# Pool engine's token-gather schedule: spreading one expert's weight split over more groups, and pacing three groups that carry no split

A Trainium2 kernel in raw Bass, reviewed for correctness before it was run.

## The reference

~~~python
import numpy as np
import jax
import jax.numpy as jnp
def _softmax(x, axis=-1):
    return jax.nn.softmax(x, axis=axis)
def _gelu(x):
    return jax.nn.gelu(x, approximate=True)
def _silu(x):
    return jax.nn.silu(x)
def _sigmoid(x):
    return jax.nn.sigmoid(x)
def _layernorm(x, axis=-1, eps=1e-05):
    m = jnp.mean(x, axis=axis, keepdims=True)
    v = jnp.var(x, axis=axis, keepdims=True)
    return (x - m) / jnp.sqrt(v + eps)
def _scatter_add(tgt, idx, src, axis=0):
    return tgt.at[idx].add(src)
def _segment_sum(src, seg, n):
    return jax.ops.segment_sum(src, seg, n)
kernel_name = 'mk_seq_postln_d2_jaxref_r4_d4237e'
def setup_inputs(seed: int=0):
    np.random.seed(seed)
    _w = jnp.asarray
    def _L0_attn_setup():
        import jax, jax.numpy as jnp
        import numpy as np
        import math
        B, N, D, H, G = (4, 512, 256, 16, 512)
        HD = D // H
        MAX_SEQ = 512
        STRIDE = (G - 1) / max(MAX_SEQ - 1, 1)
        def _forward(x, Wqkvg, bqkvg, wave_frequency, wave_damping, wave_phase, field_coupling, Wout, bout):
            b, n, d = x.shape
            qkvg = x @ Wqkvg.T + bqkvg
            q, k, v, gate_raw = jnp.split(qkvg, 4, axis=-1)
            to_heads = lambda t: t.reshape(b, n, H, HD).transpose(0, 2, 1, 3)
            q, k, v = (to_heads(q), to_heads(k), to_heads(v))
            seq_pos = jnp.arange(n, dtype=jnp.float32)
            field_pos = jnp.clip(seq_pos * STRIDE, 0.0, G - 2)
            idx_lo = jnp.clip(field_pos.astype(jnp.int32), 0, G - 2)
            idx_hi = idx_lo + 1
            frac = jnp.clip(field_pos - idx_lo.astype(jnp.float32), 0.0, 1.0)
            w_lo = (1.0 - frac)[None, None, :, None]
            w_hi = frac[None, None, :, None]
            q_feat = jax.nn.elu(q) + 1.0
            k_feat = jax.nn.elu(k) + 1.0
            deposit = k_feat * v
            field = jnp.zeros((b, H, G, HD), deposit.dtype)
            field = field.at[:, :, idx_lo, :].add(deposit * w_lo)
            field = field.at[:, :, idx_hi, :].add(deposit * w_hi)
            t = jnp.arange(G, dtype=jnp.float32)
            alpha = jax.nn.softplus(wave_damping)[:, None]
            omega = wave_frequency[:, None]
            phi = wave_phase[:, None]
            kernels = jnp.exp(-alpha * t[None, :]) * jnp.cos(omega * t[None, :] + phi)
            kernels = kernels / jnp.clip(jnp.sum(jnp.abs(kernels), axis=1, keepdims=True), 1e-08)
            kernel_fft = jnp.fft.rfft(kernels, n=2 * G, axis=-1)
            field_fft = jnp.fft.rfft(field, n=2 * G, axis=2)
            convolved = jnp.fft.irfft(field_fft * kernel_fft[None, :, :, None], n=2 * G, axis=2)[:, :, :G, :]
            coupling = jax.nn.softmax(field_coupling, axis=-1)
            field_c = jnp.einsum('ij,bjgd->bigd', coupling, convolved)
            gathered = field_c[:, :, idx_lo, :] * w_lo + field_c[:, :, idx_hi, :] * w_hi
            wave_output = q_feat * gathered
            gate = jax.nn.sigmoid(gate_raw).reshape(b, n, H, HD).transpose(0, 2, 1, 3)
            output = (wave_output * gate).transpose(0, 2, 1, 3).reshape(b, n, d)
            return output @ Wout.T + bout
        key = jax.random.key(seed)
        ks = jax.random.split(key, 5)
        x = jax.random.normal(ks[0], (B, N, D), jnp.float32)
        Wqkvg = jax.random.normal(ks[1], (4 * D, D), jnp.float32) * 0.02
        Wqkvg = Wqkvg.at[3 * D:].set(0.0)
        bqkvg = jnp.concatenate([jnp.zeros(3 * D, jnp.float32), jnp.full((D,), 2.0, jnp.float32)])
        wave_frequency = jnp.linspace(0.3, 4.0, H, dtype=jnp.float32)
        wave_damping = jnp.linspace(-3.0, 0.5, H, dtype=jnp.float32)
        wave_phase = jnp.linspace(0.0, math.pi, H, dtype=jnp.float32)
        field_coupling = jnp.eye(H, dtype=jnp.float32) + jax.random.normal(ks[2], (H, H), jnp.float32) * 0.01
        Wout = jax.random.normal(ks[3], (D, D), jnp.float32) * 0.02
        bout = jnp.zeros(D, jnp.float32)
        return dict(x=x, Wqkvg=Wqkvg, bqkvg=bqkvg, wave_frequency=wave_frequency, wave_damping=wave_damping, wave_phase=wave_phase, field_coupling=field_coupling, Wout=Wout, bout=bout)
    _L0_attn_in = _L0_attn_setup()
    def _L0_ffn_setup():
        import jax, jax.numpy as jnp
        import numpy as np
        BLOCK = 16
        _GRID = jnp.array([0.0, 0.5, 1.0, 1.5, 2.0, 3.0, 4.0, 6.0], dtype=jnp.float32)
        _MID = jnp.array([0.25, 0.75, 1.25, 1.75, 2.5, 3.5, 5.0], dtype=jnp.float32)
        def fp4_quant_dequant(x):
            shape = x.shape
            xb = x.reshape(shape[:-1] + (shape[-1] // BLOCK, BLOCK))
            scale = jnp.max(jnp.abs(xb), axis=-1, keepdims=True) / 6.0
            scale = jnp.maximum(scale, jnp.float32(1e-12))
            xn = xb / scale
            idx = jnp.searchsorted(_MID, jnp.abs(xn))
            q = _GRID[idx] * jnp.sign(xn) * scale
            return q.reshape(shape)
        def fp4_linear(x, w):
            xq = fp4_quant_dequant(x)
            wq = fp4_quant_dequant(w)
            return jnp.einsum('bsk,nk->bsn', xq, wq)
        key = jax.random.key(seed)
        k1, k2, k3, k4 = jax.random.split(key, 4)
        H, I = (256, 704)
        x = jax.random.normal(k1, (4, 1024, H), dtype=jnp.float32)
        w_gate = jax.random.normal(k2, (I, H), dtype=jnp.float32) * 0.02
        w_up = jax.random.normal(k3, (I, H), dtype=jnp.float32) * 0.02
        w_down = jax.random.normal(k4, (H, I), dtype=jnp.float32) * 0.02
        return {'x': x, 'w_gate': w_gate, 'w_up': w_up, 'w_down': w_down}
    _L0_ffn_in = _L0_ffn_setup()
    def _L1_attn_setup():
        import jax, jax.numpy as jnp
        import numpy as np
        B, N, DIM_IN, DIM_INNER, DIM_OUT, WINDOW = (4, 1024, 256, 256, 256, 128)
        key = jax.random.key(seed)
        k1, k2, k3, k4 = jax.random.split(key, 4)
        x = jax.random.normal(k1, (B, N, DIM_IN), dtype=jnp.float32)
        w_qkv = jax.random.normal(k2, (DIM_IN, 3 * DIM_INNER), dtype=jnp.float32) / np.sqrt(DIM_IN)
        w_out = jax.random.normal(k3, (DIM_INNER, DIM_OUT), dtype=jnp.float32) / np.sqrt(DIM_INNER)
        b_out = jax.random.normal(k4, (DIM_OUT,), dtype=jnp.float32) * 0.01
        return {'x': x, 'w_qkv': w_qkv, 'w_out': w_out, 'b_out': b_out}
    _L1_attn_in = _L1_attn_setup()
    def _L1_ffn_setup():
        import jax, jax.numpy as jnp
        import numpy as np
        TOP_K = 2
        EPS = 1e-20
        key = jax.random.key(seed)
        ks = jax.random.split(key, 8)
        B, S, H, E, D = (4, 512, 256, 8, 512)
        s = 0.02
        return {'x': jax.random.normal(ks[0], (B, S, H), dtype=jnp.float32), 'Wr': jax.random.normal(ks[1], (H, E), dtype=jnp.float32) * s, 'Wg': jax.random.normal(ks[2], (E, H, D), dtype=jnp.float32) * s, 'Wu': jax.random.normal(ks[3], (E, H, D), dtype=jnp.float32) * s, 'Wd': jax.random.normal(ks[4], (E, D, H), dtype=jnp.float32) * s, 'Sg': jax.random.normal(ks[5], (H, D), dtype=jnp.float32) * s, 'Su': jax.random.normal(ks[6], (H, D), dtype=jnp.float32) * s, 'Sd': jax.random.normal(ks[7], (D, H), dtype=jnp.float32) * s}
    _L1_ffn_in = _L1_ffn_setup()
    _d = {'L0_attn_x': _L0_attn_in['x'], 'L0_attn_Wqkvg': _L0_attn_in['Wqkvg'], 'L0_attn_bqkvg': _L0_attn_in['bqkvg'], 'L0_attn_wave_frequency': _L0_attn_in['wave_frequency'], 'L0_attn_wave_damping': _L0_attn_in['wave_damping'], 'L0_attn_wave_phase': _L0_attn_in['wave_phase'], 'L0_attn_field_coupling': _L0_attn_in['field_coupling'], 'L0_attn_Wout': _L0_attn_in['Wout'], 'L0_attn_bout': _L0_attn_in['bout'], 'L0_ffn_w_gate': _L0_ffn_in['w_gate'], 'L0_ffn_w_up': _L0_ffn_in['w_up'], 'L0_ffn_w_down': _L0_ffn_in['w_down'], 'L1_attn_w_qkv': _L1_attn_in['w_qkv'], 'L1_attn_w_out': _L1_attn_in['w_out'], 'L1_attn_b_out': _L1_attn_in['b_out'], 'L1_ffn_Wr': _L1_ffn_in['Wr'], 'L1_ffn_Wg': _L1_ffn_in['Wg'], 'L1_ffn_Wu': _L1_ffn_in['Wu'], 'L1_ffn_Wd': _L1_ffn_in['Wd'], 'L1_ffn_Sg': _L1_ffn_in['Sg'], 'L1_ffn_Su': _L1_ffn_in['Su'], 'L1_ffn_Sd': _L1_ffn_in['Sd']}
    _x0 = _d['L0_attn_x']
    _d['L0_attn_x'] = jax.random.normal(jax.random.fold_in(jax.random.key(seed), 1), (4, 1024, 256), dtype=_x0.dtype)
    del _x0
    return _d
def reference(L0_attn_x, L0_attn_Wqkvg, L0_attn_bqkvg, L0_attn_wave_frequency, L0_attn_wave_damping, L0_attn_wave_phase, L0_attn_field_coupling, L0_attn_Wout, L0_attn_bout, L0_ffn_w_gate, L0_ffn_w_up, L0_ffn_w_down, L1_attn_w_qkv, L1_attn_w_out, L1_attn_b_out, L1_ffn_Wr, L1_ffn_Wg, L1_ffn_Wu, L1_ffn_Wd, L1_ffn_Sg, L1_ffn_Su, L1_ffn_Sd):
    def _L0_attn_ref(x, Wqkvg, bqkvg, wave_frequency, wave_damping, wave_phase, field_coupling, Wout, bout):
        import jax, jax.numpy as jnp
        import numpy as np
        import math
        B, N, D, H, G = (4, 512, 256, 16, 512)
        HD = D // H
        MAX_SEQ = 512
        STRIDE = (G - 1) / max(MAX_SEQ - 1, 1)
        def _forward(x, Wqkvg, bqkvg, wave_frequency, wave_damping, wave_phase, field_coupling, Wout, bout):
            b, n, d = x.shape
            qkvg = x @ Wqkvg.T + bqkvg
            q, k, v, gate_raw = jnp.split(qkvg, 4, axis=-1)
            to_heads = lambda t: t.reshape(b, n, H, HD).transpose(0, 2, 1, 3)
            q, k, v = (to_heads(q), to_heads(k), to_heads(v))
            seq_pos = jnp.arange(n, dtype=jnp.float32)
            field_pos = jnp.clip(seq_pos * STRIDE, 0.0, G - 2)
            idx_lo = jnp.clip(field_pos.astype(jnp.int32), 0, G - 2)
            idx_hi = idx_lo + 1
            frac = jnp.clip(field_pos - idx_lo.astype(jnp.float32), 0.0, 1.0)
            w_lo = (1.0 - frac)[None, None, :, None]
            w_hi = frac[None, None, :, None]
            q_feat = jax.nn.elu(q) + 1.0
            k_feat = jax.nn.elu(k) + 1.0
            deposit = k_feat * v
            field = jnp.zeros((b, H, G, HD), deposit.dtype)
            field = field.at[:, :, idx_lo, :].add(deposit * w_lo)
            field = field.at[:, :, idx_hi, :].add(deposit * w_hi)
            t = jnp.arange(G, dtype=jnp.float32)
            alpha = jax.nn.softplus(wave_damping)[:, None]
            omega = wave_frequency[:, None]
            phi = wave_phase[:, None]
            kernels = jnp.exp(-alpha * t[None, :]) * jnp.cos(omega * t[None, :] + phi)
            kernels = kernels / jnp.clip(jnp.sum(jnp.abs(kernels), axis=1, keepdims=True), 1e-08)
            kernel_fft = jnp.fft.rfft(kernels, n=2 * G, axis=-1)
            field_fft = jnp.fft.rfft(field, n=2 * G, axis=2)
            convolved = jnp.fft.irfft(field_fft * kernel_fft[None, :, :, None], n=2 * G, axis=2)[:, :, :G, :]
            coupling = jax.nn.softmax(field_coupling, axis=-1)
            field_c = jnp.einsum('ij,bjgd->bigd', coupling, convolved)
            gathered = field_c[:, :, idx_lo, :] * w_lo + field_c[:, :, idx_hi, :] * w_hi
            wave_output = q_feat * gathered
            gate = jax.nn.sigmoid(gate_raw).reshape(b, n, H, HD).transpose(0, 2, 1, 3)
            output = (wave_output * gate).transpose(0, 2, 1, 3).reshape(b, n, d)
            return output @ Wout.T + bout
        return _forward(x, Wqkvg, bqkvg, wave_frequency, wave_damping, wave_phase, field_coupling, Wout, bout)
    def _L0_ffn_ref(x, w_gate, w_up, w_down):
        import jax, jax.numpy as jnp
        import numpy as np
        BLOCK = 16
        _GRID = jnp.array([0.0, 0.5, 1.0, 1.5, 2.0, 3.0, 4.0, 6.0], dtype=jnp.float32)
        _MID = jnp.array([0.25, 0.75, 1.25, 1.75, 2.5, 3.5, 5.0], dtype=jnp.float32)
        def fp4_quant_dequant(x):
            shape = x.shape
            xb = x.reshape(shape[:-1] + (shape[-1] // BLOCK, BLOCK))
            scale = jnp.max(jnp.abs(xb), axis=-1, keepdims=True) / 6.0
            scale = jnp.maximum(scale, jnp.float32(1e-12))
            xn = xb / scale
            idx = jnp.searchsorted(_MID, jnp.abs(xn))
            q = _GRID[idx] * jnp.sign(xn) * scale
            return q.reshape(shape)
        def fp4_linear(x, w):
            xq = fp4_quant_dequant(x)
            wq = fp4_quant_dequant(w)
            return jnp.einsum('bsk,nk->bsn', xq, wq)
        gate = fp4_linear(x, w_gate)
        y = fp4_linear(x, w_up)
        h = jax.nn.silu(gate) * y
        return fp4_linear(h, w_down)
    def _L1_attn_ref(x, w_qkv, w_out, b_out):
        import jax, jax.numpy as jnp
        import numpy as np
        B, N, DIM_IN, DIM_INNER, DIM_OUT, WINDOW = (4, 1024, 256, 256, 256, 128)
        b, n, _ = x.shape
        w = WINDOW
        scale = DIM_INNER ** (-0.5)
        qkv = jnp.einsum('bnd,de->bne', x, w_qkv)
        q, k, v = jnp.split(qkv, 3, axis=-1)
        nw = n // w
        win = lambda t: t.reshape(b, nw, w, DIM_INNER)
        q, k, v = (win(q), win(k), win(v))
        kp = jnp.pad(k, ((0, 0), (1, 0), (0, 0), (0, 0)))
        k2 = jnp.concatenate([kp[:, :-1], kp[:, 1:]], axis=2)
        v2 = k2
        sim = jnp.einsum('bwid,bwjd->bwij', q, k2) * scale
        i, j = (w, 2 * w)
        mask = jnp.triu(jnp.ones((i, j), dtype=bool), j - i + 1)
        mask_value = -jnp.finfo(sim.dtype).max
        sim = jnp.where(mask[None, None], mask_value, sim)
        attn = jax.nn.softmax(sim, axis=-1)
        out = jnp.einsum('bwij,bwjd->bwid', attn, v2)
        out = out.reshape(b, n, DIM_INNER)[:, :n]
        return jnp.einsum('bnd,de->bne', out, w_out) + b_out
    def _L1_ffn_ref(x, Wr, Wg, Wu, Wd, Sg, Su, Sd):
        import jax, jax.numpy as jnp
        import numpy as np
        TOP_K = 2
        EPS = 1e-20
        B, S, H = x.shape
        T = B * S
        xt = x.reshape(T, H)
        scores = jax.nn.softmax(xt @ Wr, axis=-1)
        topk_w, topk_idx = jax.lax.top_k(scores, TOP_K)
        topk_w = topk_w / (topk_w.sum(axis=-1, keepdims=True) + EPS)
        g = jax.nn.silu(jnp.einsum('th,ehd->etd', xt, Wg))
        u = jnp.einsum('th,ehd->etd', xt, Wu)
        out_all = jnp.einsum('etd,edh->eth', g * u, Wd)
        tok = jnp.arange(T)[:, None]
        gathered = out_all[topk_idx, tok, :]
        out = jnp.sum(gathered * topk_w[..., None], axis=1).reshape(B, S, H)
        shared = jax.nn.silu(x @ Sg) * (x @ Su) @ Sd
        return out + shared
    x = L0_attn_x
    x = _layernorm(x + _L0_attn_ref(x, L0_attn_Wqkvg, L0_attn_bqkvg, L0_attn_wave_frequency, L0_attn_wave_damping, L0_attn_wave_phase, L0_attn_field_coupling, L0_attn_Wout, L0_attn_bout), axis=-1)
    x = _layernorm(x + _L0_ffn_ref(x, L0_ffn_w_gate, L0_ffn_w_up, L0_ffn_w_down), axis=-1)
    x = _layernorm(x + _L1_attn_ref(x, L1_attn_w_qkv, L1_attn_w_out, L1_attn_b_out), axis=-1)
    x = _layernorm(x + _L1_ffn_ref(x, L1_ffn_Wr, L1_ffn_Wg, L1_ffn_Wu, L1_ffn_Wd, L1_ffn_Sg, L1_ffn_Su, L1_ffn_Sd), axis=-1)
    return x
_drawn_inputs = setup_inputs
def setup_inputs(seed=0):
    import zlib
    import numpy as np
    out = dict(_drawn_inputs(seed))
    spreads = {'L0_attn_bout': (0.0, 0.1)}
    factors = {'L1_attn_b_out': 6.247,
     'L1_ffn_Wr': 3.867,
     'L1_ffn_Wg': 3.368,
     'L1_ffn_Wu': 3.339,
     'L1_ffn_Wd': 3.336,
     'L1_ffn_Sg': 3.046,
     'L1_ffn_Su': 3.006,
     'L1_ffn_Sd': 3.026}
    for name, (base, spread) in spreads.items():
        noise = np.random.default_rng([zlib.crc32(name.encode()), seed]).standard_normal(out[name].shape)
        drawn = base * np.exp(spread * noise) if base else spread * noise
        out[name] = jnp.asarray(drawn.astype(out[name].dtype))
    for name, factor in factors.items():
        out[name] = (out[name] * factor).astype(out[name].dtype)
    return out
~~~

## The kernel before

This version passed the check below.

Parts that the change does not touch are left out, as marked.

~~~python
import concourse.bass as bass
from concourse import mybir
from contextlib import ExitStack
F32 = mybir.dt.float32
F32R = mybir.dt.float32r
BF16, F16 = mybir.dt.bfloat16, mybir.dt.float16
U32, U16 = mybir.dt.uint32, mybir.dt.uint16
ALU = mybir.AluOpType
ACT = mybir.ActivationFunctionType
AX = mybir.AxisListType
P = 128
B, N, D = 4, 1024, 256
T = B * N
NT = T // P
TB = N // P
KD = D // P
NCH = T // 512
CH = 512
HEADS, G = 16, 512
HD = D // HEADS
LAST = G - 2
EPS = 1e-5
SCALE = D ** -0.5
TWO_PI = 6.2831850
ROUND = 12582912.0
C_ID, C_IOTA, C_CAUSAL, C_CHAN = 0, 128, 640, 896
C_HALF = 912
C_EPS = 920
C_TRI, C_ONE, C_DOWN = 928, 1056, 1184
C_TOKEN = 1192
C_END = 1224
FF = 704
FFP = 768
FT = FFP // P
E = 8
EH = 512
EW = 2 * KD * EH + EH // P * D
SLOT = 2 * EW
NE = 2 * NT + E - 1
TOKEN_0 = T // 2
DIRECT = 6
GROUPS = ((DIRECT, 8),) + tuple((i, min(i + 4, NE)) for i in range(8, NE, 4))
STAGES = 6
PARTS = 2 * (2 * KD * EH + EH // P * D) // (2 * D)
SLOTS = 3
AHEAD = 2
RX = 6
ORDER = ((0, 1, 6, 7, 4, 5, 2, 3), (4, 5, 2, 3, 0, 1, 6, 7))
COLUMN = (0, 1, 6, 7, 2, 3, 4, 5)
FEATURE = ((1, 5, 3), (3, 5, 1))
NP = NT // 2
EARLY_AT = 76 * 1024
TOP = 133 * 1024
BLK = 16
BELOW_ONE = 1 - 2.0 ** -24
MAGIC = 1.0625 * 2.0 ** 22
XB, HB = 2 * D // BLK, 2 * FF // BLK
def wait(eng, sem, n):
    if not isinstance(n, int) or n > 0:
        eng.wait_ge(sem, n)
def order(c):
    return (0, 1, 4, 5, 2, 3, 6, 7) if c == 2 else ORDER[c % 2]
def coupled(b):
    return 2 * (b + (b > 0))
def live(u, first, end):
    return not isinstance(u, int) or first <= u < end
def halves(c, h):
    return c // 2 * 3 + h if isinstance(c, int) else (c - h) + (c - h) // 2 + h
def build(nc, cst, xT, x, wqkvgT, wave_cols, bias_cols, coupling_rows, woutT, bout, wgu_rows, wd_rows, wqk_T, wo_rows, bo, wr, experts, out):
    ctx = ExitStack()
    with ctx:
# ... lines 72 to 80 left out
        def sem(name):
            return ctx.enter_context(nc.semaphore(name))
        arena = ctx.enter_context(nc.sbuf_tensor("arena", [P, 206 * 1024 // 4], F32))
        base = nc.sbuf_base - 206 * 1024
        PS = ctx.enter_context(nc.psum_tensor("PS", [P, 8, 512], F32))
        X = sb("X", [P, NT, D])
        C = sb("C", [P, C_END])
# ... lines 88 to 90 left out
        rstd = sb("rstd", [P, 8])
        zrow = sb("zrow", [P, D])
        kept = place["at"]
        XS = nc.dram_tensor("tokens_by_expert", [NE * P, D], F32).ap()
        XD = nc.dram_tensor("tokens", [T, D], F32).ap()
        XTD = nc.dram_tensor("tokens_transposed", [NCH, P, KD, CH], F32).ap()
        YS = nc.dram_tensor("expert_outputs", [NE * P, D], F32).ap()
# ... lines 98 to 104 left out
        MC = sb("MC", [P, KD, D])
        we = [sb("we_0", [P, 2 * FFP])]
        QG = sb("QG", [P, KD, 2, N])
        DEP = sb("DEP", [P, KD, CH])
# ... lines 109 to 111 left out
        Y = sb("Y", [P, KD, CH])
# ... lines 113 to 139 left out
        WD = sb("WD", [P, FT, D])
# ... lines 141 to 147 left out
        ffn_end = place["at"]
        place["at"] = kept
        place["at"] += 2 * 4 * 2 * FFP
        wrow = sb("wrow", [P, 2 * FFP])
        wsc, winv = sb("wsc", [P, 2 * FFP // BLK]), sb("winv", [P, 2 * FFP // BLK])
        wq1, wq2 = sb("wq1", [P, 2 * FFP]), sb("wq2", [P, 2 * FFP], BF16)
        assert place["at"] <= kept + 32 * 1024
        place["at"] = kept
        hs = sb("hs", [P, 2, FF])
        assert place["at"] <= kept + 4 * 4 * FFP
        place["at"] = ffn_end
        htf = sb("htf", [P, 2, FT, P])
        (ld_b, q_scaled, q_sized, q_grid, wq_b, wt, wt_hi, wt_lo, xq_n, xq_m, xq_a, xq_b, xt, xt_hi, xt_lo, gu, hs_done, hq_b, ht, ht_hi,
         down, b_sum, b_mv, b_rs, b_ln, up_) = (sem("b_" + n) for n in (
            "ld", "q_scaled", "q_sized", "q_grid", "wq_b", "wt", "wt_hi", "wt_lo", "xq_n", "xq_m", "xq_a", "xq_b", "xt", "xt_hi", "xt_lo",
            "gu", "hs_done", "hq_b", "ht", "ht_hi", "down", "sum", "mv", "rs", "ln", "up"))
        assert place["at"] <= kept + TOP
        place["at"] = kept + TOP
        rx = sb("rx", [P, RX, KD, CH])
        place["at"] = kept + TOP + 8 * 1024
        cw = sb("cw", [P, 3, KD, D])
        cwh, cwl = sb("cwh", [P, 3, KD, D], F32R), sb("cwl", [P, 3, KD, D], F32R)
        QKh, QKl = sb("QKh", [P, 2, KD, D], F32R), sb("QKl", [P, 2, KD, D], F32R)
        ob2 = sb("ob2", [P, D])
        place["at"] = kept
        XTh, XTl = sb("XTh", [P, 2, KD, P + CH], F32R), sb("XTl", [P, 2, KD, P + CH], F32R)
        YTh, YTl = sb("YTh", [P, 2, KD, CH], F32R), sb("YTl", [P, 2, KD, CH], F32R)
        Zh, Zl = sb("Zh", [P, 2, 5, D], F32R), sb("Zl", [P, 2, 5, D], F32R)
        cmv, crs, cnm = sb("cmv", [P, 2, 4, 2]), sb("crs", [P, 2, 4]), sb("cnm", [P, 2, 4])
        sc = sb("sc", [P, 4, D])
        sneg, ssum, sinv = (sb(n, [P, 4]) for n in ("sneg", "ssum", "sinv"))
        PTh, PTl = sb("PTh", [P, 4, D], F32R), sb("PTl", [P, 4, D], F32R)
        assert place["at"] <= kept + EARLY_AT
        (c_ld, c_whi, c_wlo, c_wp, c_xt, c_xhi, c_xlo, c_y, c_yhi, c_ylo, c_z, c_zhi, c_zlo, c_sim, c_max,
         c_exp, c_pt, c_phi, c_plo, c_pv, c_res, c_bias, c_mv, c_rs, c_ln) = (sem("c_" + n) for n in (
            "ld", "whi", "wlo", "wp", "xt", "xhi", "xlo", "y", "yhi", "ylo", "z", "zhi", "zlo", "sim", "max",
            "exp", "pt", "phi", "plo", "pv", "res", "bias", "mv", "rs", "ln"))
        place["at"] = kept + EARLY_AT
        place["at"] += 4 * SLOT
        SWh, SWl = sb("SWh", [P, EW], F32R), sb("SWl", [P, EW], F32R)
        shared_raw = nc.alloc_sbuf_tensor_at("shared_raw", [P, EW], F32, offset=base + place["at"] - 4 * EW)
        wrr = sb("wrr", [P, KD, P])
        pos = sb("pos", [P, 2, NT], mybir.dt.int32)
        token_of = sb("token_of", [P, NE], mybir.dt.int32)
        freed = sb("freed", [P, 4])
        gate = sb("gate", [P, 2, NT])
        of_tile = sb("of_tile", [P, NE + 1], mybir.dt.int32)
        cum_tiles = sb("cum_tiles", [P, E], mybir.dt.int32)
        xe = sb("xe", [P, 2, D])
        ye = sb("ye", [P, 2, D])
        assert place["at"] <= kept + TOP
        Hh, Hl = sb("Hh", [P, 4, CH], F32R), sb("Hl", [P, 4, CH], F32R)
        gs, hb = sb("gs", [P, 2, EH]), sb("hb", [P, 2, EH])
        wide_down = nc.alloc_sbuf_tensor_at("wide_down", [P, EH // P * D], F32, offset=base + place["at"] + 4 * 1024)
        inner = [nc.alloc_sbuf_tensor_at(f"inner{c}", [P, 4, CH], F32, offset=base + place["at"] - 8 * 1024 * (3 - c)) for c in range(AHEAD)]
        heh, hel = sb("heh", [P, 2, 4, P], F32R), sb("hel", [P, 2, 4, P], F32R)
        place["at"] = kept
        in_tile = sb("in_tile", [P, NT, 2, NE + 1], F16)
        inc_ = sb("inc_", [P, NT, E])
        tri, ones = sb("tri", [P, P], F32R), sb("ones", [P, P], F32R)
        rt = [sb(f"rt{i}", [P, NT]) for i in range(6)]
        r8 = [sb(f"r8{i}", [P, E]) for i in range(5)]
        assert place["at"] <= kept + 12 * 1024
        place["at"] = kept + TOP + 30112
        oh2, slot, tot, tmp = (sb(n, [P, NT, E]) for n in ("oh2", "slot", "tot", "tmp"))
        ohr = sb("ohr", [P, NT * E], F32R)
        place["at"] = kept + TOP + 30112
        xd = sb("xd", [P, DIRECT - 2, D])
        place["at"] = kept
        even_rows = sb("even_rows", [P, 2, 4, D])
        xeh, xel = sb("xeh", [P, 2, KD, P], F32R), sb("xel", [P, 2, KD, P], F32R)
        DTh, DTl = sb("DTh", [P, 2, KD, CH], F32R), sb("DTl", [P, 2, KD, CH], F32R)
        slot_at = place["at"]
        EWs = sb("EWs", [P, SLOTS * SLOT], F32R)
        raw_of = [nc.alloc_sbuf_tensor_at(f"raw_of{n}", [P, EW], F32, offset=base + slot_at + 4 * (n * SLOT + EW)) for n in range(SLOTS)]
        hi_of, lo_of = ([EWs[:, n * SLOT + i * EW:n * SLOT + (i + 1) * EW] for n in range(SLOTS)] for i in range(2))
        place["at"] = slot_at - 8 * 1024 - 16 * 1024 - 4 * 1024
        late_rows = sb("late_rows", [P, KD, CH])
        place["at"] = slot_at + 4 * SLOT
        in_row = sb("in_row", [P, NT, 2, P], F16)
        posf, tilef = sb("posf", [P, NT, 2]), sb("tilef", [P, NT, 2])
        tile_of, row_of = sb("tile_of", [P, NT, 2, 2], F16), sb("row_of", [P, NT, 2, 2], F16)
        bigt = sb("bigt", [P, NE + 1, E])
        past, third = sb("past", [P, NE + 1]), sb("third", [P, NE + 1])
        columns = sb("columns", [P, P], F16)
        sco, oh1 = sb("sco", [P, NT, E]), sb("oh1", [P, NT, E])
        tokens = sb("tokens", [P, NT, 4], F16)
        assert place["at"] <= slot_at + 8 * SLOT
        place["at"] = slot_at
        gathered = [sb(f"gathered{c}", [P, 2, 4, D]) for c in range(NCH)]
        mv4 = sb("mv4", [P, NCH, 4, 2])
# ... lines 239 to 274 left out
        BANK = (6, 4) + (6, 0) * ((NCH - 2) // 2)
        def down_parts(c, j):
            return 2 * AHEAD + 5 * (c - AHEAD) + (j + 1 if j < 3 else 5)
        TABLES = ((cosA, sinA, F2), (cosB, sinB, S2))
# ... lines 279 to 342 left out
        def _(act):
# ... lines 344 to 490 left out
            def step(u, par):
# ... lines 492 to 503 left out
                if live(u, 2, NP + 2):
                    h_high(2 * u - 4, 0)
                if isinstance(u, int) and (u == 0 or u == 2):
                    means(2 + u // 2)
                if live(u, 0, NP):
# ... lines 509 to 587 left out
            def step_chunk(c, h):
# ... lines 589 to 598 left out
                if live(c, -1, NCH - 1):
                    z_high(c + 1, 1 - h)
                if isinstance(c, int) and c == NCH - 1:
                    rows_copied(0)
                    rows_copied(1)
                if isinstance(c, int) and c == NCH:
                    for n in range(2, 5):
                        rows_copied(n)
# ... lines 607 to 634 left out
            for n in range(4 * AHEAD):
                act.wait_ge(d_gu, n + 1)
                wait(act, d_hb, n - 1)
                act.activation(gs[:, n % 2], PS[:, 2 + 2 * (n % 2)], ACT.Silu).then_inc(d_si, 1)
            def normalise(c, first, end):
                act.wait_ge(d_rs, c + 1)
                for i in range(first, end):
                    last_ = act.activation(X[:, 4 * c + i], X[:, 4 * c + i], ACT.Identity, scale=rstd4[:, c, i:i + 1], bias=nmr4[:, c, i:i + 1])
                last_.then_inc(d_ln, 1)
            def shared(c, chunks=((), (), (), ())):
                for j in range(4):
# ... lines 646 to 651 left out
                    act.activation(Hh[:, j], hb[:, j % 2], ACT.Copy).then_inc(d_hhi, 1)
                    if j == 0 and c < NCH - 1:
                        act.wait_ge(d_xlo, c + 1)
                        load_rows(c + 1)
                    if j == 2 and c < NCH - 1:
                        x_high_late(c + 1)
                    for piece in chunks[j]:
# ... lines 659 to 671 left out
            def rows(i, h):
                act.dma_start(xe[:, h], XS[bass.ds(i * P, P)]).then_inc(d_xe[h], 16)
            def tile(i, h, groups=None, first=False, final=False):
                if not first:
                    h_high_e(i - 1, 1 - h)
                silu_e(i, h)
                if not final:
                    x_high_e(i + 1, 1 - h)
                    if not isinstance(i, int) or DIRECT <= i + 3 < NE:
                        if groups is not None:
                            act.wait_ge(d_rows, 16 * groups)
                        rows(i + 3, 1 - h)
            x_high_e(0, 0)
            tile(0, 0, first=True)
            for i in range(1, 5):
                tile(i, i % 2, groups=1 if i == 3 else None)
            with act.Fori(0, NE // 4 - 2) as g:
                for i in range(5, 9):
                    tile(4 * g + i, i % 2, groups=g + 2 if i == 5 else None)
            act.wait_ge(d_rows, 16 * len(GROUPS))
            load_rows(AHEAD)
            for i in range(4 * (NE // 4) - 3, NE):
# ... lines 694 to 707 left out
        def _(pool):
            pool.memset(zrow[:], 0.0)
            pool.wait_ge(ld_c, 16)
            pool.wait_ge(dve_s, 2)
# ... lines 712 to 718 left out
            def inverse_deviation(b):
                pool.wait_ge(mv_done, b + 1)
                wait(pool, ln_done, b)
                pool.tensor_tensor(rstd[:], mv[:, :, 1], C[:, C_EPS:C_EPS + TB], ALU.add)
                pool.tensor_tensor(nmr[:], zrow[:, 0:TB], mv[:, :, 0], ALU.subtract)
                pool.drain()
                pool.tensor_tensor(rstd[:], rstd[:], C[:, C_HALF:C_HALF + TB], ALU.pow)
# ... lines 726 to 753 left out
            def deviation(v, par):
                pool.wait_ge(b_mv, v + 1)
                wait(pool, b_ln, v - 1)
                pool.tensor_tensor(brs[:, par], bmv[:, par, :, 1], C[:, C_EPS:C_EPS + 2], ALU.add)
                pool.tensor_tensor(bnm[:, par], zrow[:, 0:2], bmv[:, par, :, 0], ALU.subtract)
                pool.drain()
                pool.tensor_tensor(brs[:, par], brs[:, par], C[:, C_HALF:C_HALF + 2], ALU.pow)
# ... lines 761 to 788 left out
            def deviation2(c, h):
                pool.wait_ge(c_mv, c + 1)
                wait(pool, c_ln, c - 1)
                pool.tensor_tensor(crs[:, h], cmv[:, h, :, 1], C[:, C_EPS:C_EPS + 4], ALU.add)
                pool.tensor_tensor(cnm[:, h], zrow[:, 0:4], cmv[:, h, :, 0], ALU.subtract)
                pool.drain()
                pool.tensor_tensor(crs[:, h], crs[:, h], C[:, C_HALF:C_HALF + 4], ALU.pow)
                pool.drain()
                pool.tensor_tensor(cnm[:, h], cnm[:, h], crs[:, h], ALU.mult).then_inc(c_rs, 1)
            def step_chunk(c, h):
                if live(c, -2, NCH - 2):
                    add_bias(c + 2, h)
                if live(c, 1, NCH + 1):
                    deviation2(c - 1, 1 - h)
            pool.wait_ge(up_, NT)
            pool.memset(XTh[:, 0, :, 0:P].bitcast(F32), 0.0)
            pool.memset(XTl[:, 0, :, 0:P].bitcast(F32), 0.0).then_inc(c_bias, 1)
            add_bias(0, 0)
            step(NP + 1, 1)
            add_bias(1, 1)
            step(NP + 2, 0)
            step_chunk(0, 0)
            step_chunk(1, 1)
            with pool.Fori(1, B - 1) as b:
                for h in range(2):
                    step_chunk(2 * b + h, h)
            for c in range(NCH - 2, NCH + 1):
                step_chunk(c, c % 2)
            def split_expert(e):
                n = (e + 2) % SLOTS
                hi, lo, raw = (t.rearrange("p (n d) -> p n d", d=D) for t in (hi_of[n], lo_of[n], raw_of[n][:]))
                pool.tensor_tensor(hi, raw, zrow[:, :].unsqueeze(1).to_broadcast([P, EW // D, D]), ALU.add)
                pool.drain()
                pool.tensor_tensor(lo, raw, hi.bitcast(F32), ALU.subtract).then_inc(w_ready, 1)
            def split_part(e, n):
                place_, half, cols = (e + 2) % SLOTS, n % 2, slice(n // 2 * 2 * D, (n // 2 + 1) * 2 * D)
                hi, lo, raw = (t[:, cols].rearrange("p (n d) -> p n d", d=D) for t in (hi_of[place_], lo_of[place_], raw_of[place_]))
                if half == 0:
                    pool.tensor_tensor(hi, raw, zrow[:, :].unsqueeze(1).to_broadcast([P, 2, D]), ALU.add).then_inc(high_part, 1)
                else:
                    pool.wait_ge(high_part, PARTS // 2 * (e - 2) + n // 2 + 1)
                    last_ = pool.tensor_tensor(lo, raw, hi.bitcast(F32), ALU.subtract)
                    if n == PARTS - 1:
                        last_.then_inc(w_ready, 1)
            def fetch(out_, i, done):
                pool.indirect_dma_start(out=out_, out_offset=None, in_=XD,
                                        in_offset=bass.IndirectOffsetOnAxis(ap=token_of[:, i:i + 1], axis=0)).then_inc(done, 16)
            def keep(g):
                first, end = GROUPS[g]
                pool.wait_ge(d_stage[g % 2], 16 * sum(GROUPS[n][1] - GROUPS[n][0] for n in range(g % 2, g + 1, 2)))
                wait(pool, d_rows, 16 * g)
                pool.dma_start(XS[first * P:end * P].rearrange("(n p) d -> p n d", p=P), stages[g % STAGES][:, 0:end - first]).then_inc(d_rows, 16)
            def gather_tokens(first, end, split=None, part=0, every_=2):
                for g in range(first, end):
                    if g >= STAGES:
                        pool.wait_ge(d_rows, 16 * (g - STAGES + 1))
                    for n, i in enumerate(range(*GROUPS[g])):
                        fetch(stages[g % STAGES][:, n], i, d_stage[g % 2])
                        if split is not None and n % every_ == every_ - 1:
                            split_part(split, part)
                            part += 1
                    if g > 0:
                        keep(g - 1)
            def load_expert(e):
                if e >= SLOTS:
                    used = pool.value_load(cum_tiles[0:1, e - SLOTS:e - SLOTS + 1], min_val=1, max_val=NE)
                    pool.wait_ge(e_dn, used)
                    pool.tensor_tensor(freed[:], zrow[:, 0:4], zrow[:, 0:4], ALU.add)
                pool.dma_start(raw_of[(e + 2) % SLOTS][:], experts[e]).then_inc(d_raw2, 16)
            def loaded(e):
                pool.wait_ge(d_raw2, 16 * (e - 1))
                split_expert(e)
            pool.wait_ge(x_kept, 16 * NCH)
            pool.wait_ge(d_token_of, 1)
            for i in range(DIRECT):
                if i >= 2:
                    pool.wait_ge((d_row0, d_row1)[i % 2], 16 * (i // 2))
                fetch(xe[:, i] if i < 2 else xd[:, i - 2], i, (d_row0, d_row1)[i % 2])
            load_expert(2)
            gather_tokens(0, 2)
            pool.wait_ge(d_dn, 2 * AHEAD)
            pool.wait_ge(d_raw2, 16)
            gather_tokens(2, 8, split=2)
            gather_tokens(8, 9)
            load_expert(3)
            gather_tokens(9, 10)
            pool.wait_ge(d_raw2, 16 * 2)
            gather_tokens(10, 12, split=3, every_=1)
            gather_tokens(12, 14, split=3, part=8)
            gather_tokens(14, len(GROUPS))
            load_expert(4)
            keep(len(GROUPS) - 1)
            loaded(4)
            for e in range(5, E):
                load_expert(e)
                loaded(e)
            def gather(c):
                for t in range(4):
                    for j in range(2):
                        pool.indirect_dma_start(out=gathered[c][:, j, t], out_offset=None, in_=YS,
                                                in_offset=bass.IndirectOffsetOnAxis(ap=pos[:, j, 4 * c + t:4 * c + t + 1], axis=0)
                                                ).then_inc(d_gr_last if c == NCH - 1 and t >= 2 else d_gr[c], 16)
                        if c < 6:
                            pool.tensor_tensor(pause[:, 4 * c + t, j], zrow[:, 0:28], zrow[:, 0:28], ALU.add)
            def deviation4(n, first, end, strips=slice(0, 4), done=d_rs):
                chunks, width = slice(first, end), strips.stop - strips.start
                eps, half = (C[:, at:at + width].unsqueeze(1).to_broadcast([P, end - first, width]) for at in (C_EPS, C_HALF))
                zeros = zrow[:, 0:width].unsqueeze(1).to_broadcast([P, end - first, width])
                pool.tensor_tensor(rstd4[:, chunks, strips], mv4[:, chunks, strips, 1], eps, ALU.add)
                pool.tensor_tensor(nmr4[:, chunks, strips], zeros, mv4[:, chunks, strips, 0], ALU.subtract).then_inc(p_dev, 1)
                pool.wait_ge(p_dev, 2 * n + 1)
                pool.tensor_tensor(rstd4[:, chunks, strips], rstd4[:, chunks, strips], half, ALU.pow).then_inc(p_dev, 1)
                pool.wait_ge(p_dev, 2 * n + 2)
                pool.tensor_tensor(nmr4[:, chunks, strips], nmr4[:, chunks, strips], rstd4[:, chunks, strips], ALU.mult).then_inc(done, end - first)
            pool.wait_ge(e_st0, 16 * ((NE + 1) // 2))
            pool.wait_ge(e_st1, 16 * (NE // 2))
            for c in range(NCH - 1):
                gather(c)
            pool.wait_ge(d_mv, 4)
            deviation4(0, 0, 4)
            gather(NCH - 1)
            pool.wait_ge(d_mv, 6)
            deviation4(1, 4, 6)
            pool.wait_ge(d_mv, 7)
            deviation4(2, 6, 7)
            pool.wait_ge(d_mv, 8)
            deviation4(3, 7, 8, slice(0, 2))
            pool.wait_ge(d_mv_last, 1)
            deviation4(4, 7, 8, slice(2, 4), d_rs_last)
        @block.vector
        def _(dve):
            def split_low(b, h):
                dve.wait_ge(x_hi, 2 * b + h + 1)
                dve.tensor_tensor(xl[:, h], xraw[:, h], xh[:, h].bitcast(F32), ALU.subtract).then_inc(x_lo, 1)
            def weight_low(k):
# ... lines 924 to 935 left out
            dve.wait_ge(ld_cp, 16)
            dve.tensor_reduce(cs[:, 0], cpl[:], AX.X, ALU.max, negate=True).then_inc(dve_s, 1)
            dve.memset(sm[:, 14], TWO_PI / 4)
            dve.memset(sm[:, 15], 0.0)
# ... lines 940 to 1080 left out
            def wave(b, par):
                for m in range(KD):
                    dve.wait_ge(coup, coupled(b) + m + 1)
                    dve.tensor_copy(gcol[:, m:m + 1], PS[:, m, LAST:LAST + 1])
                    dve.tensor_tensor(Wv[:, par, m, 0:LAST + 1], PS[:, m, 0:LAST + 1], QG[:, m, par, 0:LAST + 1], ALU.mult).then_inc(wave0, 1)
            def residual(b, first=0, end=TB // 2):
                dve.wait_ge(ld_x, 16)
                for i in range(first, end):
                    dve.wait_ge(oproj, TB * b + 2 * i + 2)
                    rows = X[:, bass.ds(b * TB + 2 * i, 2)]
# ... lines 1091 to 1093 left out
            def largest(s_, src):
                dve.tensor_reduce(s_, blocks(src), AX.X, ALU.max, apply_absolute_value=True)
            def scales(s_, inv):
                dve.drain()
# ... lines 1098 to 1219 left out
            def hidden(t, i):
                dve.wait_ge(hs_done, t + 1)
                dve.tensor_tensor(hv[:, i].rearrange("p (a c) -> p a c", a=2), PS[:, 2:4, 0:FF // 2],
                                  hs[:, i].rearrange("p (a c) -> p a c", a=2), ALU.mult).then_inc(up_, 1)
            def step(u, par, weights=False):
                has_x, has_h = live(u, -1, NP - 2), live(u, 1, NP + 1)
                if has_h:
                    dve.drain()
                    h_largest(u - 1, 1 - par)
                if isinstance(u, int) and u == -1:
                    x_low(0, 0)
                if has_x:
                    x_largest(u + 2, par)
                if has_x or has_h:
                    part = slice(0 if has_x else XB, XB + HB if has_h else XB)
                    scales(qsc[:, par, part], qinv[:, part])
                if has_x:
                    x_scaled(u + 2, par)
# ... lines 1238 to 1261 left out
            over_scale(wq1[:], wrow[:], winv[:], q_scaled)
            step(0, 0, weights=True)
            step(1, 1)
            dve.wait_ge(ln_done, 2)
# ... lines 1266 to 1305 left out
            def masked(c):
                for w in range(2):
# ... lines 1308 to 1312 left out
                    dve.drain()
                    dve.tensor_reduce(sneg[:, 2 * w:2 * w + 2], sc[:, 2 * w:2 * w + 2], AX.X, ALU.max, negate=True).then_inc(c_max, 1)
            def p_low(c):
                dve.wait_ge(c_exp, 4 * c + 4)
# ... lines 1317 to 1506 left out
            added(0)
            def gated(c, part):
                if part == 0:
                    dve.wait_ge(d_gr[c], 16 * (8 if c < NCH - 1 else 4))
                dve.drain()
                for t in range(2 * (part % 2), 2 * (part % 2) + 2):
                    at = 4 * c + t
                    dve.scalar_tensor_tensor(X[:, at], gathered[c][:, part // 2, t], gate[:, part // 2, at:at + 1], X[:, at], ALU.mult, ALU.add)
            def statistics(c, strips=range(4), done=d_mv):
                h = c % 2 * 4
# ... lines 1517 to 1523 left out
            def shared(c, parts=((), (), (), ()), done=((), (), (), ())):
                for j in range(4):
# ... lines 1526 to 1534 left out
                    for piece in parts[j][1:]:
                        gated(*piece)
                    if j == 1 and c > AHEAD:
                        added(c - 1)
                    if j == 2 and c < NCH - 1:
                        x_low_late(c + 1)
                    for d in done[j]:
# ... lines 1542 to 1555 left out
            def y_out(i, h):
                dve.wait_ge(e_dn, i + 1)
                if not isinstance(i, int) or i >= 2:
                    dve.wait_ge(e_st[h], 8 * (i - h))
                dve.tensor_copy(ye[:, h], PS[:, 6 + h, 0:D]).then_inc(e_y, 1)
            def tile(i, h, first=False, final=False):
                if not first:
                    h_low_e(i - 1, 1 - h)
                hidden_e(i, h)
                if not final:
                    x_low_e(i + 1, 1 - h)
                if not first:
                    y_out(i - 1, 1 - h)
            x_low_e(0, 0)
            added(1)
            tile(0, 0, first=True)
            tile(1, 1)
            tile(2, 0)
# ... lines 1574 to 1581 left out
            y_out(NE - 1, 0)
            dve.wait_ge(d_rows, 16 * len(GROUPS))
            shared(2)
            shared(3, (((0, 0),), ((0, 1),), ((0, 2),), ((0, 3), (1, 0))), ((), (), (), (0,)))
# ... lines 1586 to 1603 left out
        def _(pe):
            def three(out_, wh, wl, vh, vl, first, last_):
                pe.matmul(out_, wh, vh, start=first, stop=False)
                pe.matmul(out_, wh, vl, start=False, stop=False)
                return pe.matmul(out_, wl, vh, start=False, stop=last_)
            def project(b, h, blocks=slice(0, 8)):
                c = 2 * b + h
                pe.wait_ge(x_hi, c + 1)
                for j in order(c)[blocks]:
# ... lines 1613 to 1616 left out
                    else:
                        wait(pe, dve_v, KD * (c - 1) + j - 5)
                    if h == 1 and j < 2:
                        if b == 0:
                            pe.wait_ge(act_s, 4 + j)
                        else:
                            pe.wait_ge(wave0, coupled(b) - KD + j + 1)
                    if h == 0 and 2 <= j < 6:
                        wait(pe, ln_sum, TB // 2 * (b - 1))
                    for k in range(KD):
                        pe.matmul(PS[:, j], WQh[:, k, cols], xh[:, h, k], start=k == 0, stop=False)
                    for k in range(KD):
                        if j == order(0)[0] and c == 0:
                            pe.wait_ge(wq_lo, k + 1)
                        pe.matmul(PS[:, j], WQl[:, k, cols], xh[:, h, k], start=False, stop=False)
                    if j == order(c)[0]:
                        pe.wait_ge(x_lo, c + 1)
                    for k in range(KD):
                        mm = pe.matmul(PS[:, j], WQh[:, k, cols], xl[:, h, k], start=False, stop=k == KD - 1)
                    mm.then_inc(proj, 1)
            def couple(b, c, first=0, end=CH):
                pe.wait_ge(mix_scaled, KD)
                for m in range(KD):
                    pe.wait_ge(act_q, KD * c + m + 1)
                    for k in range(KD):
                        mm = pe.matmul(PS[:, m, first:end], MC[:, k, m * P:(m + 1) * P], Y[:, k, first:end], start=k == 0, stop=k == KD - 1)
                    mm.then_inc(coup, 1)
            def out_bias(c):
# ... lines 1645 to 1647 left out
                for i in range(TB // 2):
                    pe.matmul(PS[:, 2 + i].rearrange("p (t d) -> p t d", d=D), onr[:], obr[:, 0].unsqueeze(1).to_broadcast([2, 2, D]),
                              start=True, stop=False)
            def out_project(b, first=0, end=TB):
                for i in range(first, end):
                    for k in range(KD):
                        mm = pe.matmul(PS[:, 2 + i // 2, (i % 2) * D:(i % 2 + 1) * D], Wv[:, b % 2, k, i * P:(i + 1) * P], woraw[:, k],
                                       start=False, stop=k == KD - 1 and i % 2 == 1)
                    mm.then_inc(oproj, 1)
            pe.wait_ge(wq_hi, KD)
# ... lines 1658 to 1723 left out
            def gate_up(u, par, i):
                pe.wait_ge(xt_lo, u + 1)
                wait(pe, up_, 2 * u + i)
                for w in range(4):
                    n = slice((w % 2) * (FF // 2), (w % 2 + 1) * (FF // 2))
                    if w % 2 == 0 and i == 0 and live(u, 0, 1) and isinstance(u, int):
                        pe.wait_ge(wt_lo, w + 2)
                    for k in range(KD):
# ... lines 1732 to 1804 left out
            def values(c, h):
                if not isinstance(c, int) or c + 1 < NCH:
                    pe.wait_ge(c_xlo, halves(c + 1, 1 - h) + 1)
                for w in range(4):
# ... lines 1809 to 1832 left out
            def outputs(c, h):
                pe.wait_ge(c_zlo, halves(c, h) + 1 + h)
                if not isinstance(c, int) or c + 1 < NCH:
                    pe.wait_ge(c_ylo, c + 2)
                for w in range(4):
                    pe.wait_ge(c_plo, 2 * c + w // 2 + 1)
                    js = (1,) if h == 0 and w == 0 else (0, 1)
                    for j in js:
                        mm = three(PS[:, 2 + w // 2, (w % 2) * D:(w % 2 + 1) * D], PTh[:, w, j * P:(j + 1) * P], PTl[:, w, j * P:(j + 1) * P],
# ... lines 1842 to 1903 left out
            def places():
                pe.wait_ge(d_oh, 1)
                pe.matmul(PS[:, 0, 0:NT * E], tri[:], ohr[:], start=True, stop=True).then_inc(d_pre, 1)
                pe.matmul(PS[:, 1, 0:NT * E], ones[:], ohr[:], start=True, stop=True).then_inc(d_pre, 1)
            def token_table():
                pe.wait_ge(d_tile, 1)
# ... lines 1910 to 1914 left out
                mm.then_inc(d_table, 1)
            def down_wide(c, first=0, end=4):
                bank = BANK[c]
                pe.wait_ge(d_ld, 32)
                for j in range(first, end):
                    pe.wait_ge(d_hb, 4 * c + j + 1)
                    for w in range(4):
                        mm = pe.matmul(PS[:, bank + w // 2, (w % 2) * D:(w % 2 + 1) * D], inner[c][:, j, w * P:(w + 1) * P],
                                       wide_down[:, j * D:(j + 1) * D], start=j == 0 and w % 2 == 0, stop=j == 3 and w % 2 == 1)
                        if j == 3 and w % 2:
                            mm.then_inc(d_dn, 1)
            def gate_up(c, j):
# ... lines 1927 to 1933 left out
            def down_s(c, j):
# ... lines 1935 to 1939 left out
                for w in range(4):
                    mm = three(PS[:, BANK[c] + w // 2, (w % 2) * D:(w % 2 + 1) * D], Hh[:, j, w * P:(w + 1) * P], Hl[:, j, w * P:(w + 1) * P],
                               SWh[:, at], SWl[:, at], j == 0 and w % 2 == 0, j == 3 and w % 2 == 1)
                    if w == 3 or j == 3 and w == 1:
                        mm.then_inc(d_dn, 1)
            def x_transpose_e(i, h):
                rows = xe[:, h]
                if isinstance(i, int) and i < DIRECT:
                    pe.wait_ge((d_row0, d_row1)[h], 16 * (i // 2 + 1))
                    rows = xe[:, i] if i < 2 else xd[:, i - 2]
# ... lines 1950 to 1976 left out
            def place_of(i):
                return pe.value_load(of_tile[0:1, bass.ds(i, 1)], min_val=0, max_val=SLOTS * E - 1)
            def tile(i, h, before=None, first=False, final=False):
                if not first:
                    h_transpose_e(i - 1, 1 - h)
                place = place_of(i)
                expert, at = place % E, place // E * SLOT
                pe.wait_ge(w_ready, expert + 1)
                gate_up_e(i, h, at)
                if not final:
                    x_transpose_e(i + 1, 1 - h)
                if not first:
                    if before is None:
                        before = place_of(i - 1)
                        before = before // E * SLOT
# ... lines 1992 to 2008 left out
            down_wide(1, 3)
            at = tile(0, 0, first=True)
            pe.wait_ge(d_add, 2 * AHEAD)
            at = tile(1, 1, at)
# ... lines 2013 to 2035 left out
OUT_SHAPE = (P, NT, D)
# ... lines 2037 to 2085 left out
def kernel(**inputs):
# ... lines 2087 to 2091 left out
    args = [nc.dram_tensor(name, a.shape, mybir.dt.from_np(a.dtype), kind="ExternalInput").ap() for name, a in arrays.items()]
    y = nc.dram_tensor("y", OUT_SHAPE, F32, kind="ExternalOutput").ap()
# ... lines 2094 to 2097 left out
~~~

## The change

The Pool engine gathers token rows into staging tiles while it also splits expert 3's weights into high and low parts. The change spreads that split evenly, one part after every second gather over groups 10 to 15, in place of a dense stretch followed by a sparse one. In groups 8, 9 and 16, which carry no split, a drain and a small add into a scratch tensor follow each gather, so that gathers are issued at a steadier rate. The scratch tensor `spare_time` is placed beside `freed` among the long-lived small tensors.

~~~diff
--- before.py
+++ after.py
@@ -189,8 +189,9 @@
         wrr = sb("wrr", [P, KD, P])
         pos = sb("pos", [P, 2, NT], mybir.dt.int32)
         token_of = sb("token_of", [P, NE], mybir.dt.int32)
         freed = sb("freed", [P, 4])
+        spare_time = sb("spare_time", [P, P])
         gate = sb("gate", [P, 2, NT])
         of_tile = sb("of_tile", [P, NE + 1], mybir.dt.int32)
         cum_tiles = sb("cum_tiles", [P, E], mybir.dt.int32)
         xe = sb("xe", [P, 2, D])
@@ -837,17 +838,20 @@
                 first, end = GROUPS[g]
                 pool.wait_ge(d_stage[g % 2], 16 * sum(GROUPS[n][1] - GROUPS[n][0] for n in range(g % 2, g + 1, 2)))
                 wait(pool, d_rows, 16 * g)
                 pool.dma_start(XS[first * P:end * P].rearrange("(n p) d -> p n d", p=P), stages[g % STAGES][:, 0:end - first]).then_inc(d_rows, 16)
-            def gather_tokens(first, end, split=None, part=0, every_=2):
+            def gather_tokens(first, end, split=None, part=0, paced=False):
                 for g in range(first, end):
                     if g >= STAGES:
                         pool.wait_ge(d_rows, 16 * (g - STAGES + 1))
                     for n, i in enumerate(range(*GROUPS[g])):
                         fetch(stages[g % STAGES][:, n], i, d_stage[g % 2])
-                        if split is not None and n % every_ == every_ - 1:
+                        if split is not None and n % 2 == 1:
                             split_part(split, part)
                             part += 1
+                        if paced:
+                            pool.drain()
+                            pool.tensor_tensor(spare_time[:], zrow[:, 0:P], zrow[:, 0:P], ALU.add)
                     if g > 0:
                         keep(g - 1)
             def load_expert(e):
                 if e >= SLOTS:
@@ -868,15 +872,14 @@
             gather_tokens(0, 2)
             pool.wait_ge(d_dn, 2 * AHEAD)
             pool.wait_ge(d_raw2, 16)
             gather_tokens(2, 8, split=2)
-            gather_tokens(8, 9)
+            gather_tokens(8, 9, paced=True)
             load_expert(3)
-            gather_tokens(9, 10)
+            gather_tokens(9, 10, paced=True)
             pool.wait_ge(d_raw2, 16 * 2)
-            gather_tokens(10, 12, split=3, every_=1)
-            gather_tokens(12, 14, split=3, part=8)
-            gather_tokens(14, len(GROUPS))
+            gather_tokens(10, 16, split=3)
+            gather_tokens(16, len(GROUPS), paced=True)
             load_expert(4)
             keep(len(GROUPS) - 1)
             loaded(4)
             for e in range(5, E):
~~~

## The check

The check is the build for the chip, then a run in the instruction-level simulator with its race detector on. The run must end, and the outputs must be finite and agree with the reference within bounds. The ways it can end:

A. it passes
B. a data race: two accesses to the same memory (SBUF, PSUM or DRAM) that nothing orders, a PSUM bank conflict among them
C. a semaphore race: a wait that different increments can meet, or an increment or clear that is not ordered with a wait and can change what the wait sees
D. deadlock or hang: instructions wait on each other for ever, whether the build finds the cycle, the simulator stops, or the run times out
E. NaN or inf turns up in an output or on the way
F. wrong values: finite, but they differ from the reference by more than the check allows
G. a read of memory that was never written or still holds another tile's data, or an access out of bounds
H. the build refuses the kernel: no space, an operand or instruction that the hardware rules do not allow, or a check of the builder such as low-precision accumulation
I. the chip stops the program with an error

## The review, before the run

**Split counts.** `PARTS` is 2·3072/512 = 12. `GROUPS` has 17 entries: (6,8), fifteen groups of four from 8 to 68, and (68,71). `gather_tokens(10, 16, split=3)` covers six groups of four with two parts each, so 12 parts. `split_part` therefore reaches `n == PARTS - 1` once and increments `w_ready` once. The `high_part` waits for e=3 run from 7 to 12 against 6 + 6 increments. `gather_tokens(2, 8, split=2)` still gives 12. Safe.

**Group coverage and hangs.** The calls cover 0–2, 2–8, 8–9, 9–10, 10–16 and 16–17, each group once. `keep(g - 1)` and the final `keep(len(GROUPS) - 1)` are unchanged. The new code adds no `wait_ge`. `load_expert(3)` and `load_expert(4)` come after the same groups as before. No new cycle is visible.

**The paced add.** It reads `zrow`, which is constant, and writes `spare_time`. Successive writes to that one buffer are separated by `pool.drain()`. Shapes are [P,128] on both sides. Safe.

**Placement.** This deserves the least trust. `spare_time` is [P, 128] F32, 512 bytes per partition, and it moves every later tensor in this run of `sb` calls. Offsets below are relative to `kept`, in bytes.

- `EARLY_AT` + 4·SLOT = 77824 + 24576 = 102400. `SWh` and `SWl` end at 126976, `wrr` at 128000, `pos` at 128256.
- With 32-byte rounding, `token_of` ends at 128544 and `freed` at 128576. Before the change, `gate`, `of_tile`, `cum_tiles`, `xe` and `ye` then ended at 133248. Now they end at 133760.
- `assert place["at"] <= kept + TOP` (136192) still holds, so the build says nothing.
- `Hh`, `Hl`, `gs`, `hb`, `heh` and `hel` follow from there, 32768 bytes in all. They used to end at 166016 and now end at 166528.
- `wide_down`, at `place["at"] + 4 * 1024` after `hb`, has the same bytes as `hel` and the same end.
- `oh2` and `xd` are pinned by `place["at"] = kept + TOP + 30112`, which is 166304.

The gap was 288 bytes, or 308 without rounding. Adding 512 makes the last 224 bytes (204 without rounding) of `wide_down` and `hel` coincide with the start of `oh2` and `xd[:, 0]`. No assert compares these two ends. The tensors are placed at explicit offsets and alias by design, so an overlap is not refused.

**Liveness of the overlap.** The shared bytes are `wide_down[:, 968:1024]`, columns 200–255 of its j=3 block. PE reads that block in `down_wide(1, 3)`, just before `tile(0, 0, first=True)`.

Pool fetches tile 2 into `xd[:, 0]` once `d_token_of` and the earlier `d_row0` increment have arrived. Its `pool.wait_ge(d_dn, 2 * AHEAD)`, the wait that would show `wide_down` to be finished, comes only after all six direct fetches. DVE's `added(1)` also follows the first expert transpose, so it gives no order either. The gather's write and PE's read are therefore unordered. If the gather lands first, token data replaces shared-expert down weights.

`oh2` is routing scratch on the same bytes, in a period when `wide_down` is probably loaded or loading; its code is not shown.

`hel[:, 1, 3]` against `xd[:, 0]` looks harmless. PE transposes tile 2 out of `xd` before tile 1's hidden rows are transposed and their low part is written.

**Other moved tensors.** `inner`, `Hh`, `Hl`, `gs` and `hb` still lie over the same dead earlier-phase tensors (`rx`, `cw`, `cwh`, `cwl`). The moved run stays within the 206 KiB arena.

**Numerics.** The split arithmetic is unchanged. Wrong values could come only from the overlap, and the race detector should report that first.

Chances: A 8%, B 78%, C 2%, D 1%, E 1%, F 7%, G 1%, H 2%, I 0%.

Forecast: B

## The result

The version read memory that it had not written, or went out of bounds.

~~~text
RuntimeError: Attempt to read data for sbuf tensor wide_down_164 (id: 122) accessed memory that's potentially conflicting with
  - oh2_184 (line 77, 
~~~

## The repair

A later version passed the same check. Against the failing version:

~~~diff
--- before.py
+++ after.py
@@ -184,19 +184,18 @@
             "exp", "pt", "phi", "plo", "pv", "res", "bias", "mv", "rs", "ln"))
         place["at"] = kept + EARLY_AT
         place["at"] += 4 * SLOT
         SWh, SWl = sb("SWh", [P, EW], F32R), sb("SWl", [P, EW], F32R)
         shared_raw = nc.alloc_sbuf_tensor_at("shared_raw", [P, EW], F32, offset=base + place["at"] - 4 * EW)
         wrr = sb("wrr", [P, KD, P])
         pos = sb("pos", [P, 2, NT], mybir.dt.int32)
         token_of = sb("token_of", [P, NE], mybir.dt.int32)
         freed = sb("freed", [P, 4])
-        spare_time = sb("spare_time", [P, P])
         gate = sb("gate", [P, 2, NT])
         of_tile = sb("of_tile", [P, NE + 1], mybir.dt.int32)
         cum_tiles = sb("cum_tiles", [P, E], mybir.dt.int32)
         xe = sb("xe", [P, 2, D])
         ye = sb("ye", [P, 2, D])
         assert place["at"] <= kept + TOP
         Hh, Hl = sb("Hh", [P, 4, CH], F32R), sb("Hl", [P, 4, CH], F32R)
         gs, hb = sb("gs", [P, 2, EH]), sb("hb", [P, 2, EH])
         wide_down = nc.alloc_sbuf_tensor_at("wide_down", [P, EH // P * D], F32, offset=base + place["at"] + 4 * 1024)
@@ -844,19 +843,19 @@
                     if g >= STAGES:
                         pool.wait_ge(d_rows, 16 * (g - STAGES + 1))
                     for n, i in enumerate(range(*GROUPS[g])):
                         fetch(stages[g % STAGES][:, n], i, d_stage[g % 2])
                         if split is not None and n % 2 == 1:
                             split_part(split, part)
                             part += 1
                         if paced:
                             pool.drain()
-                            pool.tensor_tensor(spare_time[:], zrow[:, 0:P], zrow[:, 0:P], ALU.add)
+                            pool.tensor_tensor(ohr[:, 0:P], zrow[:, 0:P], zrow[:, 0:P], ALU.add)
                     if g > 0:
                         keep(g - 1)
             def load_expert(e):
                 if e >= SLOTS:
                     used = pool.value_load(cum_tiles[0:1, e - SLOTS:e - SLOTS + 1], min_val=1, max_val=NE)
                     pool.wait_ge(e_dn, used)
                     pool.tensor_tensor(freed[:], zrow[:, 0:4], zrow[:, 0:4], ALU.add)
                 pool.dma_start(raw_of[(e + 2) % SLOTS][:], experts[e]).then_inc(d_raw2, 16)
             def loaded(e):
~~~

## Which parts matter

Each of these was run through the same check:

- only the part of the repair at lines 853 to 853 (from `pool.tensor_tensor(spare_time[:], zrow[:, 0:P], zrow[:, 0:P], ALU.add)`) of the failing version: read memory that it had not written, or went out of bounds, as before

## Why

**The fault.** The line `spare_time = sb("spare_time", [P, P])` sits in the middle of a run of `sb` calls. It adds 128 × 4 = 512 bytes per partition, and every later tensor of that run moves up with it. `wide_down` moves too, because its offset is computed from the running position: `offset=base + place["at"] + 4 * 1024`. `oh2` does not move. It starts after `place["at"] = kept + TOP + 30112`, which is `kept` + 166304.

Before the change `wide_down` ended at `kept` + 166016, which left 288 bytes free (308 if `sb`, which is left out, does not round to 32). After it, `wide_down` ends at 166528. The last 224 bytes (or 204) are now also the first bytes of `oh2`. With rounding these are `wide_down[:, 968:1024]`, 56 floats, and the first seven token tiles of `oh2`. The assert after `ye` compares only with `kept + TOP`, and 133760 is below 136192, so the build says nothing.

**How the message comes about.** The only reader of `wide_down` shown is `down_wide`. It takes `wide_down[:, j * D:(j + 1) * D]`, so only j = 3, columns 768 to 1023, touches the shared bytes. That read comes after `pe.wait_ge(d_ld, 32)`. The tool refused a read of `wide_down_164` and named `oh2_184` as the conflicting owner. The simplest reading is that the weights were loaded, the routing then wrote `oh2` over their tail, and PE came to read bytes that the simulator held to be `oh2`'s.

**What the runs of parts decide.** Changing line 853 alone, so that the paced add writes `ohr` and `spare_time` is allocated but never written, fails in the same way. So the scratch write is not the cause; the space that the allocation takes is.

**The repair.** Deleting the allocation puts the layout back as it was, and `wide_down` and `oh2` are disjoint again. That is a cure and does not merely quiet the check. Line 853 must change with it only because the name `spare_time` is gone. Its new target, `ohr`, lies after `oh2`, `slot`, `tot` and `tmp`, at `kept` + 170400, just past the end of `xd`, and costs no space. The repair keeps `paced`, the drain and the new split over groups 10 to 15, and it passes, so the schedule is not at fault.

**Not settled.** The load of `wide_down` and the writes of `oh2` are left out, so their order rests on the message. The message is cut off within its first entry. It does not say which j = 3 read failed, nor whether `xd` would also have conflicted. Whether a semaphore orders the `oh2` write against the load or the read is not shown. Deleting the allocation by itself was not run.

## On a chip

Very likely harmful on a chip, though not run: the two tensors share those SBUF bytes, so PE would use routing values as the shared expert's down weights in output columns 200 to 255 of the j = 3 block, giving wrong results with no error. If the weight load landed after the `oh2` write instead, the `oh2` entries of the first seven token tiles would be overwritten, which does harm if they are still to be read. This rests on the offsets in the code and on the order that the message implies; no skill page is needed for it.

## The review in hindsight

The review found the cause: the 512-byte shift, the 288-byte gap and the resulting overlap of `wide_down` with `oh2` and `xd`. It then chose B, and the result is G.

The step that went wrong is the choice of partner. It wrote "`oh2` is routing scratch on the same bytes, in a period when `wide_down` is probably loaded or loading; its code is not shown", left that there, and rested the forecast on the `xd` gather. "the race detector should report that first" was assumed without comparison with the simulator's other check, which refuses a read of bytes that belong to another tensor.

The code shown already suggested that `oh2` comes first. The gather into `xd` waits at `pool.wait_ge(d_token_of, 1)`, and the token table follows from the routing, which reads `ohr` and to whose scratch `oh2` appears to belong. By its own remark, `oh2` was written around the time of the load, so a j = 3 read could meet foreign bytes before any gather was issued. Such a read is refused even where a semaphore orders the two. The writes of `oh2` are left out, so their exact order could not be checked.

G was given 1%, although the overlap it had worked out leads to G as directly as to B.

## What to carry to other kernels

When a tensor is added to a run of bump-allocated tensors, recompute the end of everything behind it, including tensors placed relative to the running position, and compare it with every tensor pinned at a fixed offset. An assert partway through the run does not cover the tensors after it. When two live tensors overlap, look for the earliest read of the shared bytes after the other tensor's write: the simulator can refuse that read by ownership before any race is reported. Scratch that nobody reads can be tried in a buffer already dead, as in the passing version, so that nothing moves; check that no live tensor shares those bytes, that their last access is ordered before the scratch writes, and that their next owner's writes are ordered after them.
